# A change to a kernel

A Trainium2 kernel in raw Bass. Each change is traced through the code before it is run; then its result is given, and at the end why.

## The inputs

From the reference program:

~~~python
kernel_name = 'mk_seq_preln_d1_jaxref_r8_724a04'
_drawn_inputs = setup_inputs
def setup_inputs(seed: int=0):
    np.random.seed(seed)
    _w = jnp.asarray
    def _L0_attn_setup():
        import jax, jax.numpy as jnp
        import numpy as np
        B, S, D, H = (4, 1024, 128, 16)
        HD = D // H
        def elu_feature_map(x):
            return jax.nn.elu(x) + 1.0
        key = jax.random.key(seed)
        k1, k2, k3 = jax.random.split(key, 3)
        x = jax.random.normal(k1, (B, S, D), dtype=jnp.float32)
        w_qkv = jax.random.normal(k2, (3 * D, D), dtype=jnp.float32) * D ** (-0.5)
        w_out = jax.random.normal(k3, (D, D), dtype=jnp.float32) * D ** (-0.5)
        return {'x': x, 'w_qkv': w_qkv, 'w_out': w_out}
    _L0_attn_in = _L0_attn_setup()
    def _L0_ffn_setup():
        import jax, jax.numpy as jnp
        import numpy as np
        import math
        B, S, H, I, E = (4, 256, 128, 512, 8)
        TOP_K = 2
        CAPACITY_FACTOR = 1.25
        key = jax.random.key(seed)
        k1, k2, k3, k4, k5 = jax.random.split(key, 5)
        x = jax.random.normal(k1, (B, S, H), dtype=jnp.float32)
        W_router = jax.random.normal(k2, (E, H), dtype=jnp.float32) * (1.0 / math.sqrt(H))
        b_router = jnp.zeros((E,), dtype=jnp.float32)
        experts_inter = jax.random.normal(k3, (E, H, I), dtype=jnp.float32) * 0.02
        experts_out = jax.random.normal(k4, (E, I, H), dtype=jnp.float32) * 0.02
        return {'x': x, 'W_router': W_router, 'b_router': b_router, 'experts_inter': experts_inter, 'experts_out': experts_out}
    _L0_ffn_in = _L0_ffn_setup()
    _d = {'L0_attn_x': _L0_attn_in['x'], 'L0_attn_w_qkv': _L0_attn_in['w_qkv'], 'L0_attn_w_out': _L0_attn_in['w_out'], 'L0_ffn_W_router': _L0_ffn_in['W_router'], 'L0_ffn_b_router': _L0_ffn_in['b_router'], 'L0_ffn_experts_inter': _L0_ffn_in['experts_inter'], 'L0_ffn_experts_out': _L0_ffn_in['experts_out']}
    _x0 = _d['L0_attn_x']
    _d['L0_attn_x'] = jax.random.normal(jax.random.fold_in(jax.random.key(seed), 1), (8, 1024, 128), dtype=_x0.dtype)
    del _x0
    return _d
def setup_inputs(seed=0):
    import zlib
    import numpy as np
    out = dict(_drawn_inputs(seed))
    spreads = {'L0_ffn_b_router': (0.0, 0.8)}
    factors = {'L0_ffn_experts_inter': 2.682}
    for name, (base, spread) in spreads.items():
        noise = np.random.default_rng([zlib.crc32(name.encode()), seed]).standard_normal(out[name].shape)
        drawn = base * np.exp(spread * noise) if base else spread * noise
        out[name] = jnp.asarray(drawn.astype(out[name].dtype))
    for name, factor in factors.items():
        out[name] = (out[name] * factor).astype(out[name].dtype)
    return out
~~~

## The kernel

This version passes the check below. Parts that the changes do not touch are left out, as marked.

~~~python
from contextlib import ExitStack
import concourse.bass as bass
from concourse import mybir
F32 = mybir.dt.float32
F32R = mybir.dt.float32r
BF16 = mybir.dt.bfloat16
I32 = mybir.dt.int32
U32 = mybir.dt.uint32
ALU = mybir.AluOpType
ACT = mybir.ActivationFunctionType
AX = mybir.AxisListType
P = 128
HEADS = 16
TOP = 2
LN_EPS = 1e-5
NORM_MIN = 1e-6
ON_QUEUE = 16
WARM_UP = 20
FAR = 16384.0
class Seq:
    def __init__(self, n, parity, half):
        self.n, self.u, self.half = n, parity, half
    @staticmethod
    def fixed(n):
        return Seq(n, n % 2, n // 2)
    def shift(self, k):
        if isinstance(self.n, int):
            return Seq.fixed(self.n + k)
        v = self.u + k
        return Seq(self.n + k, v % 2, self.half + v // 2)
def wait(eng, sem, value, most=None):
    if isinstance(value, int):
        if most is not None:
            value = min(value, most)
        if value <= 0:
            return
    eng.wait_ge(sem, value)
class Chain:
    def __init__(self, eng, sem, per, first=0):
        self.eng, self.sem, self.per, self.first = eng, sem, per, first
    def begin(self, b):
        self.base, self.j = (b.n - self.first) * self.per, 0
    def tick(self, ins):
        self.j += 1
        assert self.j <= self.per
        ins.then_inc(self.sem, 1)
        return self.j
    def after(self, j):
        self.eng.wait_ge(self.sem, self.base + j)
    def link(self, ins):
        self.after(self.tick(ins))
    def end(self):
        assert self.j == self.per, (self.j, self.per)
def moe_layer(nc, x, w_qkv, w_out, w_router, b_router, w_inter, w_exp_out, out):
    NB, S, D = x.shape
    E, _, I = w_inter.shape
    TILES = S // P
    CH = 2
    TC = TILES // CH
    HD = D // HEADS
    CAP = -(-NB * S * 5 // (E * 4))
    ET = CAP // P
    PAIR = 2
    NCH = ET // PAIR
    IB = I // P
    PAY = D + E + 1
    ON = D + HEADS
    AHEAD = 2
    assert D == P and CAP % P == 0 and ET % PAIR == 0 and TC * P == 512
    x_v = x.rearrange("b (p t) d -> b p (t d)", p=P)
    out_v = out.rearrange("b (p t) d -> b p (t d)", p=P)
    out_rows = out.rearrange("b s d -> (b s) d")
    places = nc.dram_tensor("places", [E * CAP, PAY], F32).ap()
    places_v = places.rearrange("(e p t) c -> e p (t c)", e=E, p=P)
    w2_v = w_exp_out.rearrange("e (c p) h -> e p c h", p=P)
    with ExitStack() as ctx:
        def sb(name, shape, dt=F32):
            return ctx.enter_context(nc.sbuf_tensor(name, shape, dt))
        def sem(name):
            return ctx.enter_context(nc.semaphore(name))
        bank = [ctx.enter_context(nc.psum_tensor(f"bank{i}", [P, 512], F32)) for i in range(8)]
        ident = sb("ident", [P, P])
        ident_bf = sb("ident_bf", [P, P], BF16)
        before = sb("before", [P, P], BF16)
        ones_bf = sb("ones_bf", [P, P], BF16)
        head_mask = sb("head_mask", [P, HEADS, HD])
        head_sel = sb("head_sel", [P, HEADS])
        number_e = sb("number_e", [P, TILES, E])
        base_e = sb("base_e", [P, TILES, E])
        bias_e = sb("bias_e", [P, E])
        w_raw = sb("w_raw", [P, 4, P])
        wr_raw = sb("wr_raw", [E, P])
        w_t = sb("w_t", [P, 4, P])
        wr_raw_t = sb("wr_raw_t", [P, E])
        wr_t = sb("wr_t", [P, E])
        ones_f = sb("ones_f", [P, P])
        minus_one = sb("minus_one", [P, 1])
        empty = sb("empty", [P, ET, PAY])
        xs = sb("xs", [P, NB, TILES, D])
        stats = sb("stats", [P, AHEAD + NB, 2 * TILES, 6])
        ln = sb("ln", [P, 2, 10, 2 * TILES])
        xn = sb("xn", [P, 2, TILES, D + 1])
        xt = sb("xt", [P, CH, 512])
        kx = sb("kx", [P, CH, 512])
        qx = sb("qx", [P, CH, 512])
        phik = sb("phik", [P, CH, 512])
        phiqt = sb("phiqt", [P, 2, CH, 512])
        g_sb = sb("g_sb", [P, D + 1])
        gt_sb = sb("gt_sb", [P, D])
        kvn = sb("kvn", [P, ON])
        nrm = sb("nrm", [P, CH, TC * HEADS])
        rnrm = sb("rnrm", [P, CH, TC * HEADS])
        on = sb("on", [P, CH, 512])
        ot = sb("ot", [P, CH, 512])
        x1 = sb("x1", [P, 2, TILES, D])
        pay = sb("pay", [P, 2, TILES, PAY])
        x1t = sb("x1t", [P, CH, 512])
        logit = sb("logit", [P, TILES, E])
        top_val = sb("top_val", [P, TILES, 8])
        top_idx = sb("top_idx", [P, TILES, 8], U32)
        expo = sb("expo", [P, TILES, E])
        total = sb("total", [P, 2, TILES])
        chosen = sb("chosen", [P, TOP, TILES, E])
        either = sb("either", [P, TILES, E])
        taken = sb("taken", [P, E])
        base_m = sb("base_m", [P, TILES, E])
        over = sb("over", [P, TILES, E])
        place = sb("place", [P, TILES, E])
        place_k = sb("place_k", [P, TOP, TILES, E])
        mask_bf = sb("mask_bf", [P, TILES, E], BF16)
        seen = sb("seen", [P, E], BF16)
        choice = sb("choice", [P, TOP, TILES])
        spot = sb("spot", [P, 2, TOP, TILES], I32)
        rows = sb("rows", [P, 2, ET, PAY])
        w1 = sb("w1", [P, 2, I])
        w2 = sb("w2", [P, 2, IB, D])
        w1_hl = [sb(f"w1_{h}", [P, 2, I], F32R) for h in ("hi", "lo")]
        w2_hl = [sb(f"w2_{h}", [P, 2, IB, D], F32R) for h in ("hi", "lo")]
        rt_hl = [sb(f"rt_{h}", [P, 2, PAIR * P], F32R) for h in ("hi", "lo")]
        hid_hl = [sb(f"hid_{h}", [P, 2, IB, PAIR * P], F32R) for h in ("hi", "lo")]
        yt = sb("yt", [P, 2, PAIR * P])
        row_weights = sb("row_weights", [P, 2, ET, E])
        row_tokens = sb("row_tokens", [P, 2, ET], I32)
        yo = sb("yo", [P, 2, ET, D])
        w_in, wr_in = sem("w_in"), sem("wr_in")
        x_in = [sem(f"x_in{u}") for u in range(2)]
        const_z, const_done, payload_ids = sem("const_z"), sem("const_done"), sem("payload_ids")
        empty_set, empty_stored = sem("empty_set"), sem("empty_stored")
        ones_set = sem("ones_set")
        wr_summed, wr_centred = sem("wr_summed"), sem("wr_centred")
        w_turned, w_kept = sem("w_turned"), sem("w_kept")
        spread_chain, newton_chain, var_ready, log_ready, root_ready, ln_ready, xn_ready = (
            sem(s) for s in ("spread_chain", "newton_chain", "var_ready", "log_ready", "root_ready", "ln_ready",
                             "xn_ready"))
        stats1_ready, stats2_ready = sem("stats1_ready"), sem("stats2_ready")
        x_turned = [sem(f"x_turned{c}") for c in range(CH)]
        xt_ready = [sem(f"xt_ready{c}") for c in range(CH)]
        k_made, q_made = sem("k_made"), sem("q_made")
        k_exp, q_exp = sem("k_exp"), sem("q_exp")
        phik_ready, phiq_ready = sem("phik_ready"), sem("phiq_ready")
        g_half, g_made, g_kept, g_turned, gt_kept, kv_made, kvn_ready = (
            sem(s) for s in ("g_half", "g_made", "g_kept", "g_turned", "gt_kept", "kv_made", "kvn_ready"))
        o_made, o_chain, o_ready = sem("o_made"), sem("o_chain"), sem("o_ready")
        o_turned = [sem(f"o_turned{c}") for c in range(CH)]
        ot_ready = [sem(f"ot_ready{c}") for c in range(CH)]
        y_made, x1_ready = sem("y_made"), sem("x1_ready")
        x1_stored = [sem(f"x1_stored{u}") for u in range(2)]
        x1_turned = [sem(f"x1_turned{c}") for c in range(CH)]
        x1t_ready = [sem(f"x1t_ready{c}") for c in range(CH)]
        logits_made, logits_kept, shifted, exps, mask_ready, pay_x, places_read = (
            sem(s) for s in ("logits_made", "logits_kept", "shifted", "exps", "mask_ready", "pay_x",
                             "places_read"))
        choose_chain, weigh_chain, place_chain = (
            sem(s) for s in ("choose_chain", "weigh_chain", "place_chain"))
        pool_going = sem("pool_going")
        pos_made, spots_ready = sem("pos_made"), sem("spots_ready")
        sent = [sem(f"sent{u}") for u in range(2)]
        first_rows_in = [sem(f"first_rows_in{u}") for u in range(2)]
        rows_in = [sem(f"rows_in{u}") for u in range(2)]
# ... lines 180 to 192 left out
        def run(eng, step, first, last, loop):
            def doer(b, t, last_t):
                def do(work, k, *part, first=0):
                    if t - k >= first and last_t - k < NB:
                        work(b.shift(-k), *part)
                return do
# ... lines 199 to 205 left out
        def run_experts(eng, expert):
            def fixed(n):
                return Seq.fixed(n) if 0 <= n < E else None
            for n in (0, 1):
                expert(fixed(n - 1), fixed(n), fixed(n + 1))
            with eng.Fori(1, E // 2 - 1) as i:
                for u in range(2):
                    e = Seq(i * 2 + u, u, i)
                    expert(e.shift(-1), e, e.shift(1))
            for n in (E - 2, E - 1):
                expert(fixed(n - 1), fixed(n), fixed(n + 1))
# ... lines 217 to 232 left out
                if m - 1 in chunks:
                    late(*chunks[m - 1])
                if m == 1 and after:
                    split(after)
            if not after:
                last(*chunks[NCH - 2])
                late(e, NCH - 1)
                last(e, NCH - 1)
        def chunk(e, m):
            return e.n * NCH + m, (e.u * NCH + m) % 2
        block = ctx.enter_context(nc.Block())
        @block.sync
        def _(sp):
            def load_x(b):
                wait(sp, x_in[b.u], b.half * ON_QUEUE)
                sp.dma_start(xs[:, b.n].rearrange("p t d -> p (t d)"), x_v[b.n]).then_inc(x_in[b.u], ON_QUEUE)
            load_x(Seq.fixed(0))
            sp.dma_start(w_raw[:, 0:3, :], w_qkv.rearrange("(c p) d -> p c d", p=P)).then_inc(w_in, ON_QUEUE)
            sp.dma_start(w_raw[:, 3, :], w_out).then_inc(w_in, ON_QUEUE)
            sp.dma_start(wr_raw[:], w_router).then_inc(w_in, ON_QUEUE)
            sp.dma_start(bias_e[:], b_router.rearrange("(a e) -> a e", a=1).to_broadcast([P, E])).then_inc(wr_in, ON_QUEUE)
            load_x(Seq.fixed(1))
            with sp.Fori(1, NB // 2) as i:
                for u in range(2):
                    load_x(Seq(i * 2 + u, u, i))
            sp.wait_ge(empty_set, 2)
            for e in range(E):
                sp.dma_start(places_v[e], empty[:].rearrange("p t c -> p (t c)")).then_inc(empty_stored, ON_QUEUE)
            def load_weights(e):
                wait(sp, w_lo_ready, (e.half - 1) * 2 + (e.u + 1))
                sp.dma_start(w1[:, e.u], w_inter[e.n]).then_inc(w1_in[e.u], ON_QUEUE)
                sp.dma_start(w2[:, e.u], w2_v[e.n]).then_inc(w2_in[e.u], ON_QUEUE)
            def load_rows(e):
                wait(sp, r_turned, (e.half - 1) * (2 * NCH) + (e.u + 1) * NCH)
                wait(sp, tags_kept, (e.half - 1) * 2 + (e.u + 1))
                for tiles, arrived in ((slice(0, PAIR), first_rows_in), (slice(PAIR, ET), rows_in)):
                    sp.dma_start(rows[:, e.u, tiles].rearrange("p t c -> p (t c)"),
                                 places_v[e.n][:, tiles.start * PAY:tiles.stop * PAY]).then_inc(arrived[e.u], ON_QUEUE)
            for u in range(2):
                load_weights(Seq.fixed(u))
            with sp.Fori(0, NB // 2) as i:
                for u in range(2):
                    sp.wait_ge(x1_ready, (i * 2 + u) * CH + CH)
                    sp.dma_start(out_v[i * 2 + u], x1[:, u].rearrange("p t d -> p (t d)")).then_inc(x1_stored[u], ON_QUEUE)
            for u in range(2):
                sp.wait_ge(sent[u], NB // 2 * TILES * TOP * ON_QUEUE)
            for u in range(2):
                load_rows(Seq.fixed(u))
            with sp.Fori(1, E // 2) as i:
                for u in range(2):
                    load_weights(Seq(i * 2 + u, u, i))
                    load_rows(Seq(i * 2 + u, u, i))
        @block.gpsimd
        def _(pool):
            g = nc.gpsimd
            g.memset(ident[:], 0.0).then_inc(const_z, 1)
            g.memset(before[:], 1.0).then_inc(const_z, 1)
            g.memset(head_mask[:], 1.0).then_inc(const_z, 1)
            g.memset(head_sel[:], 1.0).then_inc(const_z, 1)
            g.memset(ones_bf[:], 1.0).then_inc(const_done, 1)
            g.memset(ones_f[:], 1.0).then_inc(const_done, 1)
            pool.wait_ge(const_z, 4)
            g.affine_select(out=ident[:], in_=ident[:], compare_op=ALU.not_equal, fill=1.0, base=0,
                            pattern=[[-1, P]], channel_multiplier=1).then_inc(const_done, 1)
            g.affine_select(out=before[:], in_=before[:], compare_op=ALU.is_gt, fill=0.0, base=0,
                            pattern=[[1, P]], channel_multiplier=-1).then_inc(const_done, 1)
            g.affine_select(out=head_mask[:], in_=head_mask[:], compare_op=ALU.is_ge, fill=0.0, base=0,
                            pattern=[[-HD, HEADS], [0, HD]], channel_multiplier=1).then_inc(const_z, 1)
            g.affine_select(out=head_sel[:], in_=head_sel[:], compare_op=ALU.is_ge, fill=0.0, base=0,
                            pattern=[[-HD, HEADS]], channel_multiplier=1).then_inc(const_z, 1)
            pool.wait_ge(const_z, 6)
            g.affine_select(out=head_mask[:], in_=head_mask[:], compare_op=ALU.is_ge, fill=0.0, base=HD - 1,
                            pattern=[[HD, HEADS], [0, HD]], channel_multiplier=-1).then_inc(const_done, 1)
            g.affine_select(out=head_sel[:], in_=head_sel[:], compare_op=ALU.is_ge, fill=0.0, base=HD - 1,
                            pattern=[[HD, HEADS]], channel_multiplier=-1).then_inc(const_done, 1)
            g.iota(number_e[:], pattern=[[0, TILES], [1, E]], base=0, channel_multiplier=0,
                   allow_small_or_imprecise_dtypes=True).then_inc(const_done, 1)
            g.iota(base_e[:], pattern=[[0, TILES], [CAP, E]], base=int(FAR), channel_multiplier=0,
                   allow_small_or_imprecise_dtypes=True).then_inc(const_done, 1)
            for u in range(2):
                g.iota(pay[:, u, :, D + E].bitcast(I32), pattern=[[1, TILES]], base=(u - 2) * S,
                       channel_multiplier=TILES).then_inc(payload_ids, 1)
            def send(b):
                for t in range(TILES):
                    for k in range(TOP):
                        if t == 0 and k == 0:
                            pool.wait_ge(empty_stored, E * ON_QUEUE)
                            pool.wait_ge(pay_x, b.n + 1)
                            pool.wait_ge(spots_ready, b.n + 1)
                            pool.sem_inc(pool_going, 1)
                        g.indirect_dma_start(
                            out=places, out_offset=bass.IndirectOffsetOnAxis(ap=spot[:, b.u, k, t:t + 1], axis=0),
                            in_=pay[:, b.u, t, :], in_offset=None, bounds_check=E * CAP - 1,
                            oob_is_err=False).then_inc(sent[b.u], ON_QUEUE)
            with pool.Fori(0, NB // 2) as i:
                for u in range(2):
                    send(Seq(i * 2 + u, u, i))
            def add(before, e, after):
                if before:
                    pool.wait_ge(added[before.u], (before.half + 1) * (ET * ON_QUEUE))
                for m in range(NCH):
                    for stored in x1_stored:
                        pool.wait_ge(stored, NB // 2 * ON_QUEUE)
                    pool.wait_ge(yo_ready, e.n * NCH + (m + 1))
                    pool.sem_inc(pool_going, 1)
                    for k in range(PAIR):
                        t = m * PAIR + k
                        g.indirect_dma_start(
                            out=out_rows,
                            out_offset=bass.IndirectOffsetOnAxis(ap=row_tokens[:, e.u, t:t + 1], axis=0),
                            in_=yo[:, e.u, t, :], in_offset=None, bounds_check=NB * S - 1, oob_is_err=False,
                            compute_op=ALU.add).then_inc(added[e.u], ON_QUEUE)
            run_experts(pool, add)
            for u in range(2):
                pool.wait_ge(added[u], E // 2 * ET * ON_QUEUE)
        @block.tensor
        def _(pe):
            mm, turn = nc.tensor.matmul, nc.tensor.transpose
            pe.wait_ge(const_done, 8)
            pe.wait_ge(w_in, 3 * ON_QUEUE)
            for c in range(4):
                turn(b_t0[:, c * P:(c + 1) * P], w_raw[:, c, :], ident[:])
            turn(b_t1[:, 0:E], wr_raw[:], ident[0:E, 0:E]).then_inc(w_turned, 1)
            def plus_one(b_out):
                mm(b_out[:].rearrange("p (k n) -> p k n", n=P), ones_bf[0:1, :],
                   ones_bf[0:1, :].rearrange("p (a n) -> p a n", a=1).to_broadcast([1, TC, P]), start=True, stop=False)
            def turn_x(s, c):
                pe.wait_ge(xn_ready, s.n * CH + (c + 1))
                wait(pe, x1t_ready[c], s.n - 1)
                for k in range(TC):
                    ins = turn(b_t[c][:, k * P:(k + 1) * P], xn[:, s.u, c * TC + k, 0:D], ident[:])
                ins.then_inc(x_turned[c], 1)
            def make_k(s, c):
                pe.wait_ge(xt_ready[c], s.n + 1)
                wait(pe, phik_ready, s.n * CH + c)
                plus_one(b_k)
                for k in range(TC):
                    ins = mm(b_k[:, k * P:(k + 1) * P], xt[:, c, k * P:(k + 1) * P], w_t[:, 1, :],
                             start=False, stop=(k == TC - 1))
                ins.then_inc(k_made, 1)
            def make_q(s, c):
                pe.wait_ge(xt_ready[c], s.n + 1)
                wait(pe, phiq_ready, s.n * CH + c)
                plus_one(b_q)
                mm(b_q[:], w_t[:, 0, :], xt[:, c, :], start=False, stop=True).then_inc(q_made, 1)
            def make_g(s, c):
                pe.wait_ge(phik_ready, s.n * CH + (c + 1))
                if c == 0:
                    wait(pe, kvn_ready, s.n)
                for k in range(TC):
                    ins = mm(b_g[:, 0:D + 1], phik[:, c, k * P:(k + 1) * P], xn[:, s.u, c * TC + k, :],
                             start=(c == 0 and k == 0), stop=(c == 1 and k == TC - 1))
                ins.then_inc(g_made if c else g_half, 1)
            def turn_g(s):
                pe.wait_ge(g_kept, s.n + 1)
                turn(b_g[:, GT0:GT0 + P], g_sb[:, 0:D], ident[:]).then_inc(g_turned, 1)
            def make_kv(s):
                pe.wait_ge(gt_kept, s.n + 1)
                mm(b_g[:, KV0:KV0 + P], gt_sb[:], w_t[:, 2, :], start=True, stop=True).then_inc(kv_made, 1)
            def make_o(s, c):
                if c == 0:
                    pe.wait_ge(kvn_ready, s.n + 1)
                pe.wait_ge(phiq_ready, s.n * CH + (c + 1))
                wait(pe, o_ready, s.n * CH + c)
                for k in range(TC):
                    ins = mm(o_bank[k // 2][:, (k % 2) * 256:(k % 2) * 256 + ON],
                             phiqt[:, s.u, c, k * P:(k + 1) * P], kvn[:], start=True, stop=True)
                ins.then_inc(o_made, 1)
            def turn_o(s, c):
                pe.wait_ge(o_ready, s.n * CH + (c + 1))
                wait(pe, xt_ready[c], s.n + 2, NB)
                wait(pe, x1t_ready[c], s.n)
                for k in range(TC):
                    ins = turn(b_t[c][:, k * P:(k + 1) * P], on[:, c, k * P:(k + 1) * P], ident[:])
                ins.then_inc(o_turned[c], 1)
            def make_y(s, c):
                pe.wait_ge(ot_ready[c], s.n + 1)
                if c == 0:
                    wait(pe, places_read, s.n)
                else:
                    pe.wait_ge(x1_ready, s.n * CH + 1)
                for k in range(TC):
                    ins = mm(b_y[:, k * P:(k + 1) * P], ot[:, c, k * P:(k + 1) * P], w_t[:, 3, :],
                             start=True, stop=True)
                ins.then_inc(y_made, 1)
            def turn_x1(s, c):
                pe.wait_ge(x1_ready, s.n * CH + (c + 1))
                wait(pe, ot_ready[c], s.n + 1)
                for k in range(TC):
                    ins = turn(b_t[c][:, k * P:(k + 1) * P], x1[:, s.u, c * TC + k, :], ident[:])
                ins.then_inc(x1_turned[c], 1)
            def route(s, c):
                pe.wait_ge(x1t_ready[c], s.n + 1)
                if c == 0:
                    pe.wait_ge(x1_ready, s.n * CH + CH)
                    pe.wait_ge(wr_centred, 1)
                for k in range(TC):
                    j = c * TC + k
                    ins = mm(b_y[:, j * E:(j + 1) * E], x1t[:, c, k * P:(k + 1) * P], wr_t[:],
                             start=True, stop=True)
                if c == 1:
                    ins.then_inc(logits_made, 1)
            def positions(s):
                pe.wait_ge(mask_ready, s.n + 1)
                pos = b_y[:, POS0:2 * POS0].rearrange("p (t e) -> p t e", e=E)
                mm(pos, ones_bf[:], seen[:].rearrange("p (a e) -> p a e", a=1).to_broadcast([P, TILES, E]),
                   start=True, stop=False)
                for j in range(TILES):
                    m = mask_bf[:, j:j + 1, :]
                    if j < TILES - 1:
                        mm(pos[:, j + 1:, :], ident_bf[:], m.to_broadcast([P, TILES - 1 - j, E]),
                           start=False, stop=False)
                    ins = mm(pos, before[:], m.to_broadcast([P, TILES, E]), start=False, stop=(j == TILES - 1))
                ins.then_inc(pos_made, 1)
            def step(do, t):
                do(turn_g, 1)
                do(turn_x1, 2, 1)
                do(route, 2, 0)
                do(make_kv, 1)
                do(route, 2, 1)
                do(make_o, 1, 0)
                do(turn_x, 0, 0)
                do(make_k, 0, 0)
                do(make_o, 1, 1)
                do(turn_x, 0, 1)
                do(turn_o, 1, 0)
                do(positions, 2)
                do(make_q, 0, 0)
                do(make_k, 0, 1)
                do(make_y, 1, 0)
                do(turn_o, 1, 1)
                do(make_g, 0, 0)
                do(make_y, 1, 1)
                do(make_q, 0, 1)
                do(make_g, 0, 1)
                do(turn_x1, 1, 0)
            pe.wait_ge(w_kept, 1)
            mm(b_y[:, 0:E], ones_f[:], wr_raw_t[:], start=True, stop=True).then_inc(wr_summed, 1)
            run(pe, step, 0, NB + 1, (4, 8))
            pe.wait_ge(spots_ready, NB)
            for u in range(2):
                pe.wait_ge(sent[u], NB // 2 * TILES * TOP * ON_QUEUE)
            for k in range(WARM_UP):
                turn(bank[2][:, 0:P], ident[:], ident[:])
            def products(out, weights, moving):
                terms = [(w[a], x[b]) for w, x in zip(weights, moving) for a, b in ((0, 0), (0, 1), (1, 0))]
                for j, (w, x) in enumerate(terms):
                    ins = mm(out, w, x, start=(j == 0), stop=(j == len(terms) - 1))
                return ins
            def turn_rows(e, m):
                c, v = chunk(e, m)
                if m <= 1:
                    pe.wait_ge((rows_in if m else first_rows_in)[e.u], (e.half + 1) * ON_QUEUE)
                wait(pe, rt_lo_ready, c - 1)
                for k in range(PAIR):
                    ins = turn(bank[v][:, k * P:(k + 1) * P], rows[:, e.u, m * PAIR + k, 0:D], ident[:])
                ins.then_inc(r_turned, 1)
            def hidden(e, m):
                c, v = chunk(e, m)
                if m == 0:
                    pe.wait_ge(w_lo_ready, e.n + 1)
                pe.wait_ge(rt_lo_ready, c + 1)
                for i in range(IB):
                    ins = products(bank[2 + 2 * v + i // 2][:, (i % 2) * 256:(i % 2) * 256 + PAIR * P],
                                   [[w[:, e.u, i * P:(i + 1) * P] for w in w1_hl]], [[r[:, v, :] for r in rt_hl]])
                    if i % 2:
                        ins.then_inc(h_made, 1)
            def expert_out(e, m):
                c, v = chunk(e, m)
                pe.wait_ge(h_lo_ready, c * 2 + 2)
                wait(pe, yo_ready, c - 1)
                products(bank[6 + v][:, 0:PAIR * P],
                         [[w[:, e.u, i, :] for w in w2_hl] for i in range(IB)],
                         [[h[:, v, i, :] for h in hid_hl] for i in range(IB)]).then_inc(e_made, 1)
            def turn_y(e, m):
                c, v = chunk(e, m)
                pe.wait_ge(yt_ready, c + 1)
                for k in range(PAIR):
                    ins = turn(bank[6 + v][:, 256 + k * P:256 + (k + 1) * P], yt[:, v, k * P:(k + 1) * P], ident[:])
                ins.then_inc(y_turned, 1)
            run_experts(pe, lambda before, e, after: walk(
                before, e, after, lambda e: None, turn_rows, hidden, expert_out, turn_y))
        @block.scalar
        def _(act):
            f = nc.scalar.activation
            def first_norm(s, c):
                if c == 0:
                    act.wait_ge(ln_ready, s.n + 1)
                    wait(act, g_made, s.n - 1)
                for j in range(c * TC, (c + 1) * TC):
                    ins = f(xn[:, s.u, j, 0:D], xs[:, s.n, j, :], ACT.Identity,
                            bias=ln[:, s.u, 9, TILES + j:TILES + j + 1], scale=ln[:, s.u, 8, TILES + j:TILES + j + 1])
                ins.then_inc(xn_ready, 1)
            def keep_xt(s, c):
                act.wait_ge(x_turned[c], s.n + 1)
                wait(act, q_made, (s.n - 1) * CH + (c + 1))
                nc.scalar.copy(xt[:, c, :], b_t[c][:]).then_inc(xt_ready[c], 1)
            def exp_k(s, c):
                act.wait_ge(k_made, s.n * CH + (c + 1))
                wait(act, phik_ready, (s.n - 1) * CH + (c + 1))
                f(kx[:, c, :], b_k[:], ACT.Exp, bias=minus_one[:]).then_inc(k_exp, 1)
            def exp_q(s, c):
                act.wait_ge(q_made, s.n * CH + (c + 1))
                wait(act, phiq_ready, (s.n - 1) * CH + (c + 1))
                f(qx[:, c, :], b_q[:], ACT.Exp, bias=minus_one[:]).then_inc(q_exp, 1)
            def keep_g(s):
                act.wait_ge(g_made, s.n + 1)
                wait(act, kvn_ready, s.n)
                nc.scalar.copy(g_sb[:], b_g[:, 0:D + 1]).then_inc(g_kept, 1)
            def keep_gt(s):
                act.wait_ge(g_turned, s.n + 1)
                nc.scalar.copy(gt_sb[:], b_g[:, GT0:GT0 + P]).then_inc(gt_kept, 1)
            def keep_ot(s, c):
                act.wait_ge(o_turned[c], s.n + 1)
                wait(act, y_made, (s.n - 1) * CH + (c + 1))
                nc.scalar.copy(ot[:, c, :], b_t[c][:]).then_inc(ot_ready[c], 1)
            def rough_root(s):
                act.wait_ge(var_ready, s.n + (AHEAD + 1))
                f(ln[:, s.u, 5, :], ln[:, s.u, 4, :], ACT.Ln).then_inc(log_ready, 1)
                act.wait_ge(log_ready, s.n + (AHEAD + 1))
                f(ln[:, s.u, 6, :], ln[:, s.u, 5, :], ACT.Exp, scale=-0.5).then_inc(root_ready, 1)
            def keep_x1t(s, c):
                act.wait_ge(x1_turned[c], s.n + 1)
                wait(act, logits_made, s.n)
                nc.scalar.copy(x1t[:, c, :], b_t[c][:]).then_inc(x1t_ready[c], 1)
            def payload(s, c):
                if c == 0:
                    act.wait_ge(ln_ready, s.n + (AHEAD + 1))
                    act.wait_ge(exps, s.n + 1)
                for j in range(c * TC, (c + 1) * TC):
                    ins = f(pay[:, s.u, j, 0:D], x1[:, s.u, j, :], ACT.Identity,
                            bias=ln[:, s.u, 9, j:j + 1], scale=ln[:, s.u, 8, j:j + 1])
                if c == CH - 1:
                    ins.then_inc(pay_x, 1)
            def exp_logits(s):
                wait(act, sent[s.u], s.half * (TILES * TOP * ON_QUEUE))
                act.wait_ge(shifted, s.n + 1)
                f(expo[:], expo[:], ACT.Exp).then_inc(exps, 1)
            def step(do, t):
                do(exp_k, 1, 0)
                do(payload, 3, 0)
                do(keep_xt, 1, 1)
                do(keep_ot, 2, 0)
                do(payload, 3, 1)
                do(exp_q, 1, 0)
                do(keep_ot, 2, 1)
                do(exp_k, 1, 1)
                do(exp_q, 1, 1)
                do(keep_g, 1)
                do(keep_x1t, 2, 0)
                do(rough_root, 2, first=-AHEAD)
                do(keep_gt, 1)
                do(keep_x1t, 2, 1)
                do(first_norm, 0, 0)
                do(exp_logits, 2)
                do(keep_xt, 0, 0)
                do(first_norm, 0, 1)
            nc.scalar.preload_act_table_set("natural_log_exp_and_others")
            act.wait_ge(ones_set, 1)
            run(act, step, 0, NB + 2, (4, 8))
            def split_weights(e):
                wait(act, e_made, (e.n - 1) * NCH)
                act.wait_ge(w1_in[e.u], (e.half + 1) * ON_QUEUE)
                act.wait_ge(w2_in[e.u], (e.half + 1) * ON_QUEUE)
                nc.scalar.copy(w1_hl[0][:, e.u], w1[:, e.u])
                nc.scalar.copy(w2_hl[0][:, e.u].rearrange("p i d -> p (i d)"),
                               w2[:, e.u].rearrange("p i d -> p (i d)")).then_inc(w_hi_ready, 1)
            def split_rows(e, m):
                c, v = chunk(e, m)
                act.wait_ge(r_turned, c + 1)
                wait(act, h_made, c * 2 - 2)
                nc.scalar.copy(rt_hl[0][:, v, :], bank[v][:, 0:PAIR * P]).then_inc(rt_hi_ready, 1)
            def relu(e, m):
                c, v = chunk(e, m)
                for h in range(2):
                    act.wait_ge(h_made, c * 2 + h + 1)
                    if h == 0:
                        wait(act, e_made, c - 1)
                    f(hid_hl[0][:, v, 2 * h:2 * h + 2, :].rearrange("p i n -> p (i n)"), bank[2 + 2 * v + h][:],
                      ACT.Relu).then_inc(h_hi_ready, 1)
            def keep_yt(e, m):
                c, v = chunk(e, m)
                act.wait_ge(e_made, c + 1)
                wait(act, y_turned, c - 1)
                nc.scalar.copy(yt[:, v, :], bank[6 + v][:, 0:PAIR * P]).then_inc(yt_ready, 1)
            run_experts(act, lambda before, e, after: walk(
                before, e, after, split_weights, split_rows, relu, keep_yt, lambda e, m: None))
        @block.vector
        def _(dve):
            v = nc.vector
            v.memset(empty[:], 0.0).then_inc(empty_set, 1)
            dve.wait_ge(empty_set, 1)
            v.memset(empty[:, :, D + E].bitcast(I32), NB * S).then_inc(empty_set, 1)
            v.memset(xn[:, :, :, D:D + 1], 1.0)
            v.memset(seen[:], 0.0)
# ... lines 628 to 634 left out
            def first_stats(t):
                for s in (Seq.fixed(2 * t), Seq.fixed(2 * t + 1)):
                    dve.wait_ge(x_in[s.u], (s.half + 1) * ON_QUEUE)
                    for k in range(TILES):
                        ins = v.bn_stats(stats[:, s.n, TILES + k, :], xs[:, s.n, k, :])
                    ins.then_inc(stats1_ready, 1)
            def spread(s):
                wait(dve, xn_ready, (s.n + 1) * CH)
                wait(dve, pay_x, s.n - 1)
                dve.wait_ge(stats1_ready, min(s.n + (AHEAD + 1), NB) if isinstance(s.n, int) else NB)
                wait(dve, stats2_ready, s.n + 1)
                r, st, ch = ln[:, s.u], stats[:, s.n + AHEAD], spread_links
# ... lines 647 to 656 left out
            def newton(s):
                dve.wait_ge(root_ready, s.n + (AHEAD + 1))
                r, ch = ln[:, s.u], newton_links
                ch.begin(s)
                ch.link(v.tensor_tensor(r[:, 7, :], r[:, 6, :], r[:, 6, :], ALU.mult))
                ch.link(v.scalar_tensor_tensor(out=r[:, 7, :], in0=r[:, 7, :], scalar=-0.5, in1=r[:, 4, :],
                                               op0=ALU.mult, op1=ALU.mult))
                ch.link(v.scalar_tensor_tensor(out=r[:, 8, :], in0=r[:, 7, :], scalar=1.5, in1=r[:, 6, :],
                                               op0=ALU.add, op1=ALU.mult))
                ch.end()
                v.scalar_tensor_tensor(out=r[:, 9, :], in0=r[:, 0, :], scalar=-0.5, in1=r[:, 8, :],
                                       op0=ALU.mult, op1=ALU.mult).then_inc(ln_ready, 1)
            def phi_k(s, c):
                dve.wait_ge(k_exp, s.n * CH + (c + 1))
                wait(dve, g_made if c else g_half, s.n)
                v.scalar_tensor_tensor(out=phik[:, c, :], in0=b_k[:], scalar=1.0, in1=kx[:, c, :],
                                       op0=ALU.max, op1=ALU.min).then_inc(phik_ready, 1)
            def phi_q(s, c):
                dve.wait_ge(q_exp, s.n * CH + (c + 1))
                wait(dve, o_made, (s.n - 1) * CH)
                v.scalar_tensor_tensor(out=phiqt[:, s.u, c, :], in0=b_q[:], scalar=1.0, in1=qx[:, c, :],
                                       op0=ALU.max, op1=ALU.min).then_inc(phiq_ready, 1)
            def mask_kv(s):
                dve.wait_ge(kv_made, s.n + 1)
                wait(dve, o_made, s.n * CH)
                v.tensor_tensor(kvn[:, 0:D], b_g[:, KV0:KV0 + P], head_mask[:].rearrange("p h j -> p (h j)"),
                                ALU.mult)
                v.tensor_scalar(kvn[:, D:ON], head_sel[:], g_sb[:, D:D + 1], None, ALU.mult).then_inc(kvn_ready, 1)
            def normalise_o(s, c):
                dve.wait_ge(o_made, s.n * CH + (c + 1))
# ... lines 687 to 690 left out
                else:
                    ch.base, ch.j = s.n * ch.per, ch.per // 2
                def heads(h):
                    return slice(h * 2 * HEADS, (h + 1) * 2 * HEADS)
                floored = [ch.tick(v.tensor_scalar(
                    nrm[:, c, heads(h)].rearrange("p (k n) -> p k n", k=2),
                    o_bank[h][:].rearrange("p (k n) -> p k n", n=256)[:, :, D:ON], NORM_MIN, None, ALU.max))
                    for h in range(2)]
                inverse = []
# ... lines 700 to 706 left out
                    ins = v.tensor_tensor(
                        on[:, c, h * 256:(h + 1) * 256].rearrange("p (k h j) -> p k h j", k=2, j=HD),
                        src.rearrange("p k (h j) -> p k h j", j=HD), r.to_broadcast([P, 2, HEADS, HD]), ALU.mult)
                ins.then_inc(o_ready, 1)
            def residual(s, c):
                dve.wait_ge(y_made, s.n * CH + (c + 1))
                if c == 0:
                    wait(dve, x1_stored[s.u], s.half * ON_QUEUE)
                    wait(dve, pay_x, s.n - 1)
                    wait(dve, x1_turned[1], s.n - 1)
                half = x1[:, s.u, c * TC:(c + 1) * TC, :]
                v.tensor_tensor(half, b_y[:].rearrange("p (t d) -> p t d", d=D),
                                xs[:, s.n, c * TC:(c + 1) * TC, :], ALU.add).then_inc(x1_ready, 1)
                dve.wait_ge(x1_ready, s.n * CH + (c + 1))
                for k in range(TC):
                    ins = v.bn_stats(stats[:, s.n + AHEAD, c * TC + k, :], half[:, k, :])
                if c == CH - 1:
                    ins.then_inc(stats2_ready, 1)
            def bcast_e(m):
                return m[:].rearrange("p (a e) -> p a e", a=1).to_broadcast([P, TILES, E])
            def wide(m):
                return m.rearrange("p (t a) -> p t a", a=1).to_broadcast([P, TILES, E])
            def choose(s):
                dve.wait_ge(logits_made, s.n + 1)
                dve.wait_ge(ln_ready, s.n + (AHEAD + 1))
                ch = choose_links
                ch.begin(s)
                v.tensor_tensor(logit[:], b_y[:, 0:TILES * E].rearrange("p (t e) -> p t e", e=E),
                                wide(ln[:, s.u, 8, 0:TILES]), ALU.mult).then_inc(logits_kept, 1)
                dve.wait_ge(logits_kept, s.n + 1)
                ch.link(v.tensor_tensor(logit[:], logit[:], bcast_e(bias_e), ALU.add))
                v.tensor_tensor(seen[:], seen[:], taken[:], ALU.add)
                for k in range(TILES):
                    ins = v.max(top_val[:, k, :], logit[:, k, :])
                ch.link(ins)
                v.tensor_tensor(expo[:], logit[:], top_val[:, :, 0:1].to_broadcast([P, TILES, E]),
                                ALU.subtract).then_inc(shifted, 1)
                for k in range(TILES):
                    ins = v.max_index(top_idx[:, k, :], top_val[:, k, :], logit[:, k, :])
                ch.link(ins)
                ch.link(v.tensor_tensor(
                    chosen[:], number_e[:].rearrange("p (a t) e -> p a t e", a=1).to_broadcast([P, TOP, TILES, E]),
                    top_idx[:, :, 0:TOP].rearrange("p t (k a) -> p k t a", a=1).to_broadcast([P, TOP, TILES, E]),
                    ALU.is_equal))
                ch.end()
                v.tensor_tensor(either[:], chosen[:, 0], chosen[:, 1], ALU.add)
            def weigh(s):
                dve.wait_ge(exps, s.n + 1)
                weight, number = pay[:, s.u, :, D:D + E], pay[:, s.u, :, D + E].bitcast(I32)
                ch = weigh_links
                ch.begin(s)
                summed = ch.tick(v.tensor_reduce(total[:, 0, :], expo[:], AX.X, ALU.add))
                v.tensor_scalar(number, number, 2 * S, None, ALU.add)
                ch.after(summed)
                ch.link(v.reciprocal(total[:, 1, :], total[:, 0, :]))
                ch.link(v.tensor_tensor(weight, expo[:], wide(total[:, 1, :]), ALU.mult))
                wait(dve, pos_made, s.n)
                v.scalar_tensor_tensor(out=mask_bf[:], in0=weight, scalar=0.0, in1=either[:],
                                       op0=ALU.is_gt, op1=ALU.mult).then_inc(mask_ready, 1)
                dve.wait_ge(mask_ready, s.n + 1)
                ch.link(v.scalar_tensor_tensor(out=base_m[:], in0=mask_bf[:], scalar=-FAR, in1=base_e[:],
                                               op0=ALU.mult, op1=ALU.add))
                ch.end()
            def find_places(s):
                dve.wait_ge(pos_made, s.n + 1)
                ch = place_links
                ch.begin(s)
                pos = b_y[:, POS0:2 * POS0].rearrange("p (t e) -> p t e", e=E)
                ch.tick(v.tensor_scalar(over[:], pos, float(CAP), FAR, ALU.is_ge, ALU.mult))
                v.tensor_tensor(place[:], pos, base_m[:], ALU.add).then_inc(places_read, 1)
                dve.wait_ge(places_read, s.n + 1)
                moved = ch.tick(v.tensor_tensor(place[:], place[:], over[:], ALU.add))
                v.tensor_reduce(taken[:], mask_bf[:].rearrange("p t e -> p e t"), AX.X, ALU.add)
                ch.after(moved)
                ch.link(v.tensor_tensor(
                    place_k[:].rearrange("p k t e -> p k (t e)"), chosen[:].rearrange("p k t e -> p k (t e)"),
                    place[:].rearrange("p (a t) e -> p a (t e)", a=1).to_broadcast([P, TOP, TILES * E]), ALU.mult))
                ch.link(v.tensor_reduce(choice[:], place_k[:], AX.X, ALU.add))
                ch.end()
                v.tensor_copy(spot[:, s.u], choice[:]).then_inc(spots_ready, 1)
            def step(do, t):
                do(mask_kv, 1)
                do(choose, 2)
                do(normalise_o, 1, 0)
                do(weigh, 2)
                if t <= 2:
                    first_stats(t + 1)
                do(phi_k, 0, 0)
                do(find_places, 2)
                do(normalise_o, 1, 1)
                do(residual, 1, 0)
                do(phi_q, 0, 0)
                do(phi_k, 0, 1)
                do(residual, 1, 1)
                do(spread, 1, first=-AHEAD)
                do(phi_q, 0, 1)
                do(newton, 1, first=-AHEAD)
            dve.wait_ge(w_turned, 1)
            v.tensor_copy(w_t[:].rearrange("p c d -> p (c d)"), b_t0[:])
            v.tensor_copy(wr_raw_t[:], b_t1[:, 0:E])
            dve.wait_ge(const_done, 8)
            dve.wait_ge(wr_in, ON_QUEUE)
            dve.wait_ge(payload_ids, 2)
            dve.wait_ge(ones_set, 1)
            v.tensor_copy(ident_bf[:], ident[:]).then_inc(w_kept, 1)
            dve.wait_ge(wr_summed, 1)
            v.scalar_tensor_tensor(out=wr_t[:], in0=b_y[:, 0:E], scalar=-1.0 / D, in1=wr_raw_t[:],
                                   op0=ALU.mult, op1=ALU.add).then_inc(wr_centred, 1)
            run(dve, step, -1, NB + 1, (4, 8))
            def low(out, x, hi):
                return v.tensor_tensor(out, x, hi.bitcast(F32), ALU.subtract)
            def split_weights(e):
                dve.wait_ge(w_hi_ready, e.n + 1)
                low(w1_hl[1][:, e.u], w1[:, e.u], w1_hl[0][:, e.u])
                low(w2_hl[1][:, e.u], w2[:, e.u], w2_hl[0][:, e.u]).then_inc(w_lo_ready, 1)
            def split_rows(e, m):
                c, w = chunk(e, m)
                dve.wait_ge(rt_hi_ready, c + 1)
                low(rt_hl[1][:, w, :], bank[w][:, 0:PAIR * P], rt_hl[0][:, w, :]).then_inc(rt_lo_ready, 1)
            def relu(e, m):
                c, w = chunk(e, m)
                for h in range(2):
                    dve.wait_ge(h_hi_ready, c * 2 + h + 1)
                    hi, lo = (x[:, w, 2 * h:2 * h + 2, :].rearrange("p i n -> p (i n)") for x in hid_hl)
                    v.scalar_tensor_tensor(out=lo, in0=bank[2 + 2 * w + h][:], scalar=0.0, in1=hi.bitcast(F32),
                                           op0=ALU.max, op1=ALU.subtract).then_inc(h_lo_ready, 1)
            def keep_tags(e, m):
                if m == 0:
                    dve.wait_ge(first_rows_in[e.u], (e.half + 1) * ON_QUEUE)
                    dve.wait_ge(rows_in[e.u], (e.half + 1) * ON_QUEUE)
                    wait(dve, added[e.u], e.half * (ET * ON_QUEUE))
                    v.tensor_copy(row_weights[:, e.u], rows[:, e.u, :, D:D + E])
                    v.tensor_copy(row_tokens[:, e.u], rows[:, e.u, :, D + E].bitcast(I32)).then_inc(tags_kept, 1)
            def weigh_out(e, m):
                c, w = chunk(e, m)
                dve.wait_ge(y_turned, c + 1)
                if m == 0:
                    dve.wait_ge(tags_kept, e.n + 1)
                for k in range(PAIR):
                    j = m * PAIR + k
                    ins = v.tensor_scalar(yo[:, e.u, j, :], bank[6 + w][:, 256 + k * P:256 + (k + 1) * P],
                                          row_weights[:, e.u, j, bass.ds(e.n, 1)], None, ALU.mult)
                ins.then_inc(yo_ready, 1)
            run_experts(dve, lambda before, e, after: walk(
                before, e, after, split_weights, split_rows, relu, keep_tags, weigh_out))
_INS = ["L0_attn_x", "L0_attn_w_qkv", "L0_attn_w_out", "L0_ffn_W_router", "L0_ffn_b_router",
        "L0_ffn_experts_inter", "L0_ffn_experts_out"]
_OUTS = [((8, 1024, 128), "float32")]
def kernel(**inputs):
    import numpy as _np
    import concourse.bacc as _bacc
    from concourse import mybir as _mybir
    from concourse.bass_utils import run_bass_kernel_spmd as _run
    nc = _bacc.Bacc("TRN2", target_bir_lowering=False, num_devices=1)
    arrays, args = {}, []
    for name in _INS:
        a = _np.ascontiguousarray(inputs[name])
        arrays[f"in_{name}_dram"] = a
        args.append(nc.dram_tensor(f"in_{name}_dram", a.shape, _mybir.dt.from_np(a.dtype), kind="ExternalInput").ap())
    for i, (shape, dtype) in enumerate(_OUTS):
        dt = _mybir.dt.from_np(_np.dtype(dtype))
        args.append(nc.dram_tensor(f"out_{i}_dram", shape, dt, kind="ExternalOutput").ap())
    moe_layer(nc, *args)
    r = _run(nc, [arrays], core_ids=[0])
    got = tuple(r.results[0][f"out_{i}_dram"] for i in range(len(_OUTS)))
    return got[0]
~~~

## The check

Each version is built for the chip and then run in the instruction-level simulator with its race detector on. The run must end, and the outputs must be finite and agree with the reference within bounds. A version can fail by a data race, a semaphore race, a deadlock, NaN or inf, wrong values, a read of memory that it has not written, or a refusal by the build. The simulator fills memory that was never written with NaN and refuses most reads of bytes that still belong to an earlier tile. The race detector takes semaphore waits and drains, with what follows from them, as order. Queue order serves between TensorE's matmuls and transposes, except in the row-tile case below; on another engine it does not order a compute instruction's write after an earlier compute instruction's read, whatever the distance. It also counts as data races, when nothing orders them, two engines on one PSUM bank and 32-partition quadrant, reads included; two matmuls from different row tiles of one tiling mode into one bank and quadrant; and two Pool instructions in which different Q7 cores both read or both write the same 16 partitions, the cores being counted from each operand's start partition. A wait on an engine's compute instruction covers its earlier compute instructions. Most reads of SBUF or PSUM bytes last written under another tensor's name are refused, padding included.

## Change 1, to the kernel above

~~~diff
--- before.py
+++ after.py
@@ -70,8 +70,8 @@
     x_v = x.rearrange("b (p t) d -> b p (t d)", p=P)
     out_v = out.rearrange("b (p t) d -> b p (t d)", p=P)
     out_rows = out.rearrange("b s d -> (b s) d")
-    places = nc.dram_tensor("places", [E * CAP, PAY], F32).ap()
-    places_v = places.rearrange("(e p t) c -> e p (t c)", e=E, p=P)
+    places = nc.dram_tensor("places", [E * CAP + P, PAY], F32).ap()
+    places_v = places[0:E * CAP, :].rearrange("(e p t) c -> e p (t c)", e=E, p=P)
     w2_v = w_exp_out.rearrange("e (c p) h -> e p c h", p=P)
     with ExitStack() as ctx:
         def sb(name, shape, dt=F32):
@@ -96,6 +96,7 @@
         ones_f = sb("ones_f", [P, P])
         minus_one = sb("minus_one", [P, 1])
         empty = sb("empty", [P, ET, PAY])
+        spare = sb("spare", [P, 1])
         xs = sb("xs", [P, NB, TILES, D])
         stats = sb("stats", [P, AHEAD + NB, 2 * TILES, 6])
         ln = sb("ln", [P, 2, 10, 2 * TILES])
@@ -309,6 +310,8 @@
                    allow_small_or_imprecise_dtypes=True).then_inc(const_done, 1)
             g.iota(base_e[:], pattern=[[0, TILES], [CAP, E]], base=int(FAR), channel_multiplier=0,
                    allow_small_or_imprecise_dtypes=True).then_inc(const_done, 1)
+            g.iota(spare[:], pattern=[[0, 1]], base=E * CAP, channel_multiplier=1,
+                   allow_small_or_imprecise_dtypes=True).then_inc(const_done, 1)
             for u in range(2):
                 g.iota(pay[:, u, :, D + E].bitcast(I32), pattern=[[1, TILES]], base=(u - 2) * S,
                        channel_multiplier=TILES).then_inc(payload_ids, 1)
@@ -322,8 +325,7 @@
                             pool.sem_inc(pool_going, 1)
                         g.indirect_dma_start(
                             out=places, out_offset=bass.IndirectOffsetOnAxis(ap=spot[:, b.u, k, t:t + 1], axis=0),
-                            in_=pay[:, b.u, t, :], in_offset=None, bounds_check=E * CAP - 1,
-                            oob_is_err=False).then_inc(sent[b.u], ON_QUEUE)
+                            in_=pay[:, b.u, t, :], in_offset=None).then_inc(sent[b.u], ON_QUEUE)
             with pool.Fori(0, NB // 2) as i:
                 for u in range(2):
                     send(Seq(i * 2 + u, u, i))
@@ -348,7 +350,7 @@
         @block.tensor
         def _(pe):
             mm, turn = nc.tensor.matmul, nc.tensor.transpose
-            pe.wait_ge(const_done, 8)
+            pe.wait_ge(const_done, 9)
             pe.wait_ge(w_in, 3 * ON_QUEUE)
             for c in range(4):
                 turn(b_t0[:, c * P:(c + 1) * P], w_raw[:, c, :], ident[:])
@@ -783,7 +785,7 @@
                     place[:].rearrange("p (a t) e -> p a (t e)", a=1).to_broadcast([P, TOP, TILES * E]), ALU.mult))
                 ch.link(v.tensor_reduce(choice[:], place_k[:], AX.X, ALU.add))
                 ch.end()
-                v.tensor_copy(spot[:, s.u], choice[:]).then_inc(spots_ready, 1)
+                v.tensor_scalar(spot[:, s.u], choice[:], spare[:], None, ALU.min).then_inc(spots_ready, 1)
             def step(do, t):
                 do(mask_kv, 1)
                 do(choose, 2)
@@ -804,7 +806,7 @@
             dve.wait_ge(w_turned, 1)
             v.tensor_copy(w_t[:].rearrange("p c d -> p (c d)"), b_t0[:])
             v.tensor_copy(wr_raw_t[:], b_t1[:, 0:E])
-            dve.wait_ge(const_done, 8)
+            dve.wait_ge(const_done, 9)
             dve.wait_ge(wr_in, ON_QUEUE)
             dve.wait_ge(payload_ids, 2)
             dve.wait_ge(ones_set, 1)
~~~

### Trace

1. The hunks, in order.
 - `places` grows from `E * CAP` to `E * CAP + P` rows; `places_v` is cut back to the first `E * CAP`.
 - New SBUF tensor `spare`, [128, 1] F32.
 - A new Pool `iota` fills `spare` and raises `const_done` by 1.
 - `send` loses `bounds_check=E * CAP - 1, oob_is_err=False`.
 - The TensorE wait on `const_done` goes from 8 to 9.
 - In `find_places`, the `tensor_copy` into `spot` becomes a `tensor_scalar` with `ALU.min` and pointer `spare[:]`.
 - The VectorE wait on `const_done` goes from 8 to 9.

2. Sizes. NB = 8, S = 1024, E = 8, so CAP = ceil(8·1024·5/32) = 1280, ET = 10, PAY = 128 + 8 + 1 = 137. `places` now has 10240 + 128 = 10368 rows. `places[0:E * CAP, :]` has 10240 rows = 8·128·10, so the rearrange divides as before. `empty` still covers rows 0 to 10239, and `load_rows` reads only through `places_v`. Rows 10240 to 10367 are never read, so their being unwritten at the start makes no NaN and no unwritten read.

3. `spare`. The iota has pattern `[[0, 1]]`, base 10240 and channel multiplier 1, so partition p holds 10240 + p, exact in fp32. The output is SBUF, which Pool may write. Each core writes its own 16 partitions, and neighbouring Pool instructions write other tensors. It adds 4 bytes of data per partition, so no space sum is needed.

4. `const_done`. Its increments are `ones_bf`, `ones_f`, `ident`, `before`, `head_mask`, `head_sel`, `number_e`, `base_e`: eight, and `spare` makes nine. All come from Pool. Both printed waits ask for 9, the full total, so neither can be met without the new iota. The iota waits on nothing later, so no cycle arises. VectorE passes `dve.wait_ge(const_done, 9)` before `run(dve, ...)`, hence before the first `find_places`; `spare` is written before it is read.

5. Is the new VectorE operation legal? `choice` is [128, 2, 8] F32 in SBUF, the scalar is [P, 1] F32 in SBUF, and the output `spot[:, s.u]` is [128, 2, 8] I32. A per-partition pointer scalar is a form the Trainium skill's VectorE page describes. There is one tensor input. The wait `ch.link(...)` on the `choice` reduction still stands before it, and the increment of `spots_ready` has moved onto the new instruction. The operation is legal and ordered on its inputs.

6. Values of `spot`. A masked entry gives `base_m` = 1280·e; adding the position within the expert gives at most 10239 while the position is below 1280. That is below 10240 + p, so `min` leaves it. Over capacity, `over` adds 16384, so the place is at least 16384 and `min` gives 10240 + p. A chosen expert with mask 0 carries `base_e` ≥ 16384 and is sent to the same spare row. Nothing is negative and the largest row is 10367, inside 10368. Dropping the bounds check therefore gives no out-of-bounds access.

7. What did the bounds check do for dropped rows? Before, an index of 16384 or more failed `bounds_check` with `oob_is_err=False`, so that partition wrote nothing. Now the same partition writes 137 words to row 10240 + p. Question: can one row be written twice inside a single DMA? Each DMA uses one column `spot[:, b.u, k, t:t + 1]`, and p differs across its 128 partitions, so no index repeats inside one DMA. That part is sound.

8. Can two different DMAs hit the same spare row? The index depends on p only, not on t, k or b. Any two drops in partition p land on row 10240 + p. How many drops are there? 8192 tokens with two choices make 16384 assignments for 10240 places, so at least 6144 are dropped, whatever the router bias. There are only 8·8·2 = 128 scatter DMAs and 128 spare rows; 6144 drops over 128 rows average 48 per row. By the pigeonhole principle repeats are certain.

9. Does anything order those DMAs? In `send`, for batch b, the waits on `empty_stored`, `pay_x` and `spots_ready` are taken only at t = 0, k = 0. The other 15 DMAs follow with no wait. Each raises `sent[b.u]`, but Pool never waits on `sent` in this loop. The nearest waiter is `exp_logits`: `wait(act, sent[s.u], s.half * (TILES * TOP * ON_QUEUE))`. For batch 4 that asks for 2·256 = 512 on `sent[0]`, the end of batches 0 and 2. Through `exps`, `weigh` and `spots_ready`, it orders batch b after batch b − 2, but never the 16 DMAs of one batch among themselves.

10. Do repeats occur inside one batch? A batch has 2048 assignments. Total capacity is 10240, which even a perfectly even router exhausts after five batches; batch 7 then drops all 2048, that is all 16 assignments of every partition. With uneven use some capacity may survive later, yet 6144 drops fall in eight batches, so some batch has at least 768 drops on 128 partitions. That is six per partition on average, so some partition has two in that batch. Those two are writes to the same 137 words by unordered DMAs.

11. Could the queue count as the order? All are issued by Pool on one queue. The Trainium skill's DMA page says two DMAs through the same engine are not ordered: a later one may complete while an earlier write is unfinished, and only a wait on the completion semaphore orders them. The queue therefore does not close it. The bytes that survive are never read, so the output stays right, but the accesses are still an unordered write pair in DRAM.

12. Did the earlier version have the same overlap? In-capacity places are unique for each (expert, position), and dropped rows were not written, so its scatters touched disjoint rows. If the detector took the whole of `places` as each scatter's footprint, those scatters would already overlap and that version could not pass; so the verdict turns on the rows actually written, which are new here. How the detector forms an indirect footprint is not on the page, and this is the remaining doubt.

13. `normalise_o`, `run`, `spread` and `walk` are partly left out; the changed lines do not rest on them.

14. Weighing. Shapes, counts, operand rules and values all close. The one fault is the shared spare row per partition, written by many scatters in flight without a wait between them. It follows from the assignment count on every seed. The forecast is a data race in DRAM; should the detector not resolve scattered rows, the version would pass with correct values.

Verdict before the run: it fails with a data race (chance of passing: 25 in 100).

### Result

The version failed with a data race.

~~~text
RaceCondition: Single-core race (core 0)
WRITE(places) without proper synchronization with prior op WRITE(places) that updates sent0 to 288, but this WRITE only waited on sent0 >= 256. Both are SDMA packets (numbered per (queue, engine) ring, over the whole run, in the order their producers registered them): prior is packet #33 on SWDGE queue 0 (qPoolDynamic) engine 1; current is packet #34 on SWDGE queue 0 (qPoolDynamic) engine 1: same ring (engine 1), but no packet from #33 up to (not including) #34 carries DMB or WB, and a bit on the later packet itself orders nothing before it. Remedy: DMB or WB on the earlier packet (or one betw [cut]
Prior Instruction I-249 :  PL DMACopy out=[dt.float32@places_set:[[137, 10368], [1, 137]]] in=[dt.float32@pay_set:[[2192, 128], [1, 137]], dt.int32@spot_set+8:[[32, 128], [1, 1]], R[Pool_last_index_247]] queue=qPoolDynamic mode=Copy oob_is_err=True cce_op=AluOpType.bypass single_packet=False ant_dge_precooked=False  update:S[sent0]+=16
Current Instruction I-252 :  PL DMACopy out=[dt.float32@places_set:[[137, 10368], [1, 137]]] in=[dt.float32@pay_set+137:[[2192, 128], [1, 137]], dt.int32@spot_set+1:[[32, 128], [1, 1]], R[Pool_last_index_250]] queue=qPoolDynamic mode=Copy oob_is_err=True cce_op=AluOpType.bypass single_packet=False ant_dge_precooked=False  update:S[sent0]+=16
~~~

## Trying a fix

Steps 8 to 11 found it: `sent0` reaching 288 is the prior second scatter of a parity-0 batch (`t` = 0, `k` = 1). The current third scatter (`t` = 1, `k` = 0) waited only for 256, and both hit row 10240 + p. Each needs its own spare rows.

~~~diff
--- before.py
+++ after.py
@@ -71,5 +71,5 @@
     out_v = out.rearrange("b (p t) d -> b p (t d)", p=P)
     out_rows = out.rearrange("b s d -> (b s) d")
-    places = nc.dram_tensor("places", [E * CAP + P, PAY], F32).ap()
+    places = nc.dram_tensor("places", [E * CAP + 2 * TOP * TILES * P, PAY], F32).ap()
     places_v = places[0:E * CAP, :].rearrange("(e p t) c -> e p (t c)", e=E, p=P)
     w2_v = w_exp_out.rearrange("e (c p) h -> e p c h", p=P)
@@ -97,5 +97,5 @@
         minus_one = sb("minus_one", [P, 1])
         empty = sb("empty", [P, ET, PAY])
-        spare = sb("spare", [P, 1])
+        spare = sb("spare", [P, 2, TOP, TILES])
         xs = sb("xs", [P, NB, TILES, D])
         stats = sb("stats", [P, AHEAD + NB, 2 * TILES, 6])
@@ -311,5 +311,5 @@
             g.iota(base_e[:], pattern=[[0, TILES], [CAP, E]], base=int(FAR), channel_multiplier=0,
                    allow_small_or_imprecise_dtypes=True).then_inc(const_done, 1)
-            g.iota(spare[:], pattern=[[0, 1]], base=E * CAP, channel_multiplier=1,
+            g.iota(spare[:].rearrange("p u k t -> p (u k t)"), pattern=[[P, 2 * TOP * TILES]], base=E * CAP, channel_multiplier=1,
                    allow_small_or_imprecise_dtypes=True).then_inc(const_done, 1)
             for u in range(2):
@@ -786,5 +786,5 @@
                 ch.link(v.tensor_reduce(choice[:], place_k[:], AX.X, ALU.add))
                 ch.end()
-                v.tensor_scalar(spot[:, s.u], choice[:], spare[:], None, ALU.min).then_inc(spots_ready, 1)
+                v.tensor_tensor(spot[:, s.u], choice[:], spare[:, s.u], ALU.min).then_inc(spots_ready, 1)
             def step(do, t):
                 do(mask_kv, 1)
~~~

Each parity, choice, tile and partition gets its own row, 10240 to 14335, still below the dropped minimum 16384. Reuse comes two batches later, after `exp_logits` has waited for `sent` and passed that order through `exps` and `spots_ready`. `spare` grows to 128 bytes per partition, within the roughly 184 KiB used. Counts stay the same. The small risks are the two-input `min` with an I32 output and the detector's view of reuse. Chance of passing: 91 in 100.

The patched version passed the check.

The run confirms that separate rows for the scatters of one batch clear the race, and that reusing them two batches later passes; it was not run on a chip. The patch cures the fault: no row is named twice without a wait between. It adds no wait and keeps the change's scatter without the `bounds_check` argument, giving up only the single spare row per partition for 3968 more DRAM rows and a larger `spare`. The printed code shows no other place to mend.

## Why change 1 failed

The deciding rule is on the Trainium skill's DMA page: being on one ring does not order the writes of two DMAs, and here nothing awaited the first one's completion semaphore before the second was issued. Before change 1, `bounds_check` with `oob_is_err=False` suppressed the dropped writes, and in-capacity rows are unique. Rows past `E * CAP` are never loaded, so by the code no output on a chip would change; not run.

The trace in hindsight. Step 8 found the shared row and step 9 the missing waits, with step 11 closing the queue. The counts hold: at least 6144 drops, 16 scatters per batch, 128 in all. Step 10 proved only that some batch must collide; the message puts the pair in batch 2. Step 12's doubt over the scatter's footprint is settled: both instructions print the whole of `places`, yet the patched version also scatters into that tensor without order inside a batch and passes, so the detector resolves rows. Step 9's order of batch b after batch b − 2 is what lets the patched version reuse its spare rows.

To carry over. When a bounds-checked drop in a scatter becomes a write to a spare row, check that no two scatters in flight can name the same row, even if nobody reads it.
